# A change to a kernel

A Trainium2 kernel in raw Bass. Each change is traced through the code before it is run; then its result is given, and at the end why.

## The inputs

From the reference program:

~~~python
kernel_name = 'mk_gnn_resnorm_d2_gnn_r64_1a8d89'
~~~

The reference program's inputs, by name, type and shape:

~~~text
x: float32 [50000, 128]
src: int32 [25000]
dst: int32 [25000]
edge_attr_128: float32 [25000, 128]
L0_gnn_W1: float32 [256, 256]
L0_gnn_b1: float32 [256]
L0_gnn_W2: float32 [256, 128]
L0_gnn_b2: float32 [128]
L1_gnn_qkv_w: float32 [384, 128]
L1_gnn_qkv_b: float32 [384]
L1_gnn_out_w: float32 [128, 128]
L1_gnn_out_b: float32 [128]
~~~

## The kernel

This version passes the check below. Parts that the changes do not touch are left out, as marked.

~~~python
from contextlib import ExitStack
import concourse.bass as bass
from concourse import mybir
F32 = mybir.dt.float32
BF16 = mybir.dt.bfloat16
I32 = mybir.dt.int32
ALU = mybir.AluOpType
ACT = mybir.ActivationFunctionType
P = 128
NODES = 50000
EDGES = 25000
TILES = 4
GROUP = TILES * P
NG = -(-NODES // GROUP)
EG = -(-EDGES // GROUP)
EPAD = EG * GROUP
ET = EPAD // P
EROW = EPAD // P
HID = 256
HEADS = 8
HD = P // HEADS
EPS = 1e-5
FAR = 1.0e30
PAD_NODE = NODES
SKIP = 65536.0
ZROWS = -(-NODES // (EG * P))
ZSTEP = P * ZROWS
def build(nc, x, attr, dst_tile, next_tile, src_tile, dst_row, prev_row, first_dst, last_dst, w1, b1, w2, b2, qkv_wT, qkv_b, out_wT,
          out_b, ident_c, head_sum_c, out):
    table_d = nc.dram_tensor("table_scratch", (NODES, P), F32).ap()
    same_d = nc.dram_tensor("same_scratch", (EPAD,), BF16).ap()
    reset_d = nc.dram_tensor("reset_scratch", (EPAD,), BF16).ap()
    rcount_d = nc.dram_tensor("rcount_scratch", (EPAD,), F32).ap()
    bias_d = nc.dram_tensor("bias_scratch", (6, P), BF16).ap()
    ctx = ExitStack()
    with ctx:
        def sb(name, shape, dt=F32):
            return ctx.enter_context(nc.sbuf_tensor(name, shape, dt))
        def sem(name):
            return ctx.enter_context(nc.semaphore(name))
        ident = sb("ident", [P, P])
        head_sum = sb("head_sum", [P, P])
        w1_sb = sb("w1_sb", [P, 2, HID])
        w2_sb = sb("w2_sb", [P, 2, P])
        qkvw_sb = sb("qkvw_sb", [P, 3 * P])
        outw_sb = sb("outw_sb", [P, P])
        b1_sb = sb("b1_sb", [P, 2])
        qkvb_sb = sb("qkvb_sb", [P, 3])
        outb_bc = sb("outb_bc", [P, P])
        bias_row = sb("bias_row", [1, 2, P])
# ... lines 51 to 53 left out
        ones3 = sb("ones3", [3, P], BF16)
        one1 = sb("one1", [1, 1])
        eps = sb("eps", [P, 1])
        zeros = sb("zeros", [P, 4 * P])
        src_i = sb("src_i", [P, ET], I32)
        scatter_i = sb("scatter_i", [P, ET], I32)
        gather_i = sb("gather_i", [P, ET], I32)
        rcount_t = sb("rcount_t", [P, ET])
        start_row = sb("start_row", [1, P + 1])
        start_in = sb("start_in", [P, 1])
        needs = sb("needs", [P, 3])
        needs_i = sb("needs_i", [1, 3 * P], I32)
# ... lines 66 to 68 left out
        rows = sb("rows", [P, EG, TILES, P])
        attr_sb = sb("attr_sb", [P, 4, TILES, P])
        attr_tail = sb("attr_tail", [P, TILES, P])
        same_sb = sb("same_sb", [P, 4, GROUP], BF16)
        sumT = sb("sumT", [P, 4, GROUP])
        xn = sb("xn", [P, 4, TILES, P])
        an = sb("an", [P, 4, TILES, P])
# ... lines 76 to 89 left out
        def lend(tensor, n, cols, dt=F32, parts=P):
            flat = tensor[:, :, :, :].rearrange("p a b c -> p (a b c)")[0:parts, n * EROW:n * EROW + cols]
            return flat if dt == F32 else flat.bitcast(dt)
# ... lines 93 to 96 left out
        rcount_r = lend(x1, 0, EROW)
        dst_i, next_i = lend(x1, 1, EROW, I32), lend(x1, 2, EROW, I32)
        dst_f, next_f, inner_f, scatter_f = (lend(x1, n, EROW) for n in (3, 4, 5, 6))
        first_i, first_f, first_c = lend(x1, 7, EG, I32, NG), lend(x1, 8, EG, parts=NG), lend(x1, 9, EG, parts=NG)
        edge_end_i, edge_end = lend(o2, 0, 1, I32), lend(o2, 1, 1)
        last_i, last_f = lend(o2, 2, 1, I32, EG), lend(o2, 3, 1, parts=EG)
        base_i, base_f, base_c = lend(o2, 4, NG, I32, EG), lend(o2, 5, NG, parts=EG), lend(o2, 6, NG, parts=EG)
        zbase_i, zbase_f, zbase_c = lend(o2, 7, EG, I32, EG), lend(o2, 8, EG, parts=EG), lend(o2, 9, EG, parts=EG)
        same_bf = sb("same_bf", [P, EROW], BF16)
        reset_bf = sb("reset_bf", [P, EROW], BF16)
        rcount_l = xn[0:ET // 2, 0, 0:2, :]
        src_idx = sb("src_idx", [P, 4, TILES], I32)
        out_idx = sb("out_idx", [P, 4, TILES], I32)
        xs = attr_sb
        reset_sb = same_sb
        xsT, xdT = xT, aT
        qT, keep = hT[:, 0, 0, :], hT[:, 0, 1, :]
        qk = hT[:, 1, :, :]
# ... lines 115 to 121 left out
        rden = sb("rden", [P, TILES, HEADS])
        z3, o3 = xn, an
        xd = sb("xd", [P, 2, GROUP])
        st3 = sb("st3", [P, TILES, 6])
        mv3 = sb("mv3", [P, 4, TILES, 2])
        sd3 = sb("sd3", [P, 4, TILES])
        rs3 = sb("rs3", [P, 4, TILES])
        nb3 = sb("nb3", [P, 4, TILES])
        banks = [ctx.enter_context(nc.psum_tensor(f"bank{i}", [P, GROUP], F32)) for i in range(8)]
        names = """weights_in rows_in tiles_in attr_tail_in zeroed gate_act bias_out bias_in masks_out rcount_out rcount_in
            consts_set zeros_set iota_done gate_sp gate_dve setup_v setup_t setup_c gate
            a_T a_scan a_back a_mean
            n_T n_evac n_h n_relu n_y n_z n_stats n_aggr n_sd n_rs n_x1 n_z2 n_stats2 n_aggr2 n_sd2 n_rs2 n_nb2 n_out needs_made
            e_idx e_idx2 e_xd e_T e_evac e_q e_k e_v e_qT e_vT e_qk e_s e_mx e_keep e_drop e_rise e_decay e_prob e_pv e_den e_acc
            e_back e_rden e_attn e_attnT e_attnTs e_o e_z e_stats e_aggr e_sd e_rs e_nb e_out e_carry scattered stored needs_in""".split()
        s = {n: sem(n) for n in names}
        attr_in = [sem(f"attr_in{k}") for k in range(4)]
        zero_out = [sem(f"zero_out{k}") for k in range(4)]
        dst_in = [sem(f"dst_in{k}") for k in range(4)]
        same_in = [sem(f"same_in{k}") for k in range(4)]
        mean_out = [sem(f"mean_out{k}") for k in range(4)]
# ... lines 143 to 147 left out
        o3_out = [sem(f"o3_out{k}") for k in range(4)]
        def steps(eng, total, lag, body, begin=0):
            first = -(-(4 + lag) // 4) * 4
            last = (total - 1) // 4 * 4
            for g in range(begin, first):
                body(g, g % 4, g // 4)
            with eng.Fori(first // 4, last // 4) as i:
                for k in range(4):
                    body(i * 4 + k, k, i)
            for g in range(last, total + lag):
                body(g, g % 4, g // 4)
        def inside(g, total):
            return not isinstance(g, int) or 0 <= g < total
        def wait(eng, semaphore, value):
            if not isinstance(value, int) or value > 0:
                eng.wait_ge(semaphore, value)
        def slot_count(g, k, per, back=0):
            if isinstance(g, int):
                return ((g - k) // 4 + 1 - back) * per
            return (g - k) * (per // 4) + (1 - back) * per
        def node_base(g):
            return min(g * GROUP, NODES - GROUP) if isinstance(g, int) else g * GROUP
        def node_rows(t, g):
            return t[bass.ds(node_base(g), GROUP), :].rearrange("(p j) f -> p j f", j=TILES)
        def stand(eng, gate):
            eng.sem_inc(s[gate], 1)
        def all_uses(semaphores, total, per):
            return [(semaphores[k], slot_count((total - 1 - k) // 4 * 4 + k, k, per)) for k in range(4)]
        block = ctx.enter_context(nc.Block())
        @block.sync
        def _(sp):
            for t, src in ((cur_r, dst_row), (prev_r, prev_row)):
                sp.dma_start(t, src).then_inc(s["rows_in"], 16)
            for t, src in ((dst_i, dst_tile), (next_i, next_tile), (src_i[:, :], src_tile)):
                sp.dma_start(t, src).then_inc(s["tiles_in"], 16)
            sp.dma_start(first_i, first_dst.to_broadcast((NG, EG))).then_inc(s["needs_in"], 16)
            sp.dma_start(last_i, last_dst).then_inc(s["needs_in"], 16)
            for t, src in (
                (ident[:, :], ident_c), (head_sum[:, :], head_sum_c),
                (w1_sb[:, :, :], w1.rearrange("(c p) h -> p c h", p=P)),
                (w2_sb[:, :, :], w2.rearrange("(c p) h -> p c h", p=P)),
                (qkvw_sb[:, :], qkv_wT), (outw_sb[:, :], out_wT), (b1_sb[:, :], b1), (qkvb_sb[:, :], qkv_b),
                (outb_bc[:, :], out_b.to_broadcast((P, P))),
                (bias_row[:, 0, :], b2), (bias_row[:, 1, :], out_b),
            ):
                sp.dma_start(t, src).then_inc(s["weights_in"], 16)
            sp.wait_ge(s["zeros_set"], 2)
            full = (EDGES - (EG - 1) * GROUP) // P
            rest = EDGES - (EG - 1) * GROUP - full * P
            tail = attr[(EG - 1) * GROUP:, :]
            sp.dma_start(attr_tail[:, 0:full, :], tail[0:full * P, :].rearrange("(j p) f -> p j f", p=P))\
                .then_inc(s["attr_tail_in"], 16)
            sp.dma_start(attr_tail[0:rest, full, :], tail[full * P:full * P + rest, :])\
                .then_inc(s["attr_tail_in"], 16)
            sp.wait_ge(s["setup_v"], 9)
            sp.dma_start(same_d.rearrange("(p c) -> p c", p=P), same_bf[:, :]).then_inc(s["masks_out"], 16)
            sp.dma_start(reset_d.rearrange("(p c) -> p c", p=P), reset_bf[:, :]).then_inc(s["masks_out"], 16)
            sp.wait_ge(s["setup_v"], 14)
            sp.dma_start(rcount_d.rearrange("(p c) -> p c", p=P), rcount_r).then_inc(s["rcount_out"], 16)
            sp.wait_ge(s["rcount_out"], 16)
            sp.dma_start(rcount_l, rcount_d.rearrange("(b t p) -> t b p", b=2, p=P))\
                .then_inc(s["rcount_in"], 16)
            sp.wait_ge(s["setup_c"], 5)
            sp.dma_start(bias_d.rearrange("(a k) f -> a k f", a=1),
                         bias_part[:, :, :, :].rearrange("a k b f -> a (k b) f")).then_inc(s["bias_out"], 16)
            sp.wait_ge(s["bias_out"], 16)
            sp.dma_start(bias3[:, :, :], bias_d.rearrange("(k b) f -> k b f", b=2)).then_inc(s["bias_in"], 16)
            sp.wait_ge(s["masks_out"], 32)
            def edge_load(g, k, _=None):
                if not isinstance(g, int) or g < EG - 1:
                    wait(sp, s["a_T"], g - 3)
                    stand(sp, "gate_sp")
                    sp.dma_start(attr_sb[:, k, :, :],
                                 attr[bass.ds(g * GROUP, GROUP), :].rearrange("(j p) f -> p j f", p=P))\
                        .then_inc(attr_in[k], 16)
                if inside(g, EG):
                    wait(sp, s["a_scan"], g - 3)
                    stand(sp, "gate_sp")
                    sp.dma_start(same_sb[:, k, :],
                                 same_d[bass.ds(g * GROUP, GROUP)].unsqueeze(0).to_broadcast((P, GROUP)))\
                        .then_inc(same_in[k], 16)
            steps(sp, EG, 0, edge_load)
            sp.wait_ge(s["a_scan"], EG)
            def reset_load(g, k, _=None):
                if inside(g, EG):
                    wait(sp, s["e_keep"], g - 3)
                    stand(sp, "gate_sp")
                    sp.dma_start(reset_sb[:, k, :],
                                 reset_d[bass.ds(g * GROUP, GROUP)].unsqueeze(0).to_broadcast((P, GROUP)))\
                        .then_inc(reset_in[k], 16)
            for g in range(4):
                reset_load(g, g)
            sp.wait_ge(s["needs_made"], 1)
            def node_io(g, k, _=None):
                if inside(g, NG):
# ... lines 243 to 245 left out
                    stand(sp, "gate_sp")
                    sp.dma_start(xn[:, k, :, :], node_rows(x, g)).then_inc(node_in[k], 16)
                    sp.wait_ge(s["scattered"], need)
                    stand(sp, "gate_sp")
                    sp.dma_start(an[:, k, :, :], node_rows(table_d, g)).then_inc(node_in[k], 16)
                h, m = g - 5, (k - 5) % 4
                if inside(h, NG):
# ... lines 253 to 255 left out
                    if isinstance(h, int) and h == NG - 1:
                        sp.wait_ge(x1_out[(m - 1) % 4], slot_count(h - 1, (m - 1) % 4, 16))
                    stand(sp, "gate_sp")
                    sp.dma_start(node_rows(table_d, h), x1[:, m, :, :]).then_inc(x1_out[m], 16)
                h, m = g - 7, (k - 7) % 4
                if inside(h, NG):
                    sp.wait_ge(x1_out[m], slot_count(h, m, 16))
                    sp.sem_inc(s["stored"], 1)
                h, m = g - 8, k
                if inside(h, NG):
                    sp.wait_ge(s["n_out"], h + 1)
                    if isinstance(h, int) and h == NG - 1:
                        sp.wait_ge(o2_out[(m - 1) % 4], slot_count(h - 1, (m - 1) % 4, 16))
                    stand(sp, "gate_sp")
                    sp.dma_start(node_rows(out, h), o2[:, m, :, :]).then_inc(o2_out[m], 16)
# ... lines 271 to 273 left out
        def _(pool):
            nc.gpsimd.iota(edge_no_i, pattern=[[1, EROW]], base=0, channel_multiplier=EROW)\
                .then_inc(s["iota_done"], 1)
            nc.gpsimd.iota(edge_end_i, pattern=[[0, 1]], base=GROUP, channel_multiplier=GROUP)\
                .then_inc(s["iota_done"], 1)
            nc.gpsimd.iota(base_i, pattern=[[GROUP, NG]], base=0, channel_multiplier=0).then_inc(s["iota_done"], 1)
            nc.gpsimd.iota(zbase_i, pattern=[[ZSTEP, EG]], base=0, channel_multiplier=0).then_inc(s["iota_done"], 1)
            def scatter(target, index, source, done):
                for j in range(TILES):
                    pool.indirect_dma_start(
                        out=target, out_offset=bass.IndirectOffsetOnAxis(ap=index[:, j:j + 1], axis=0),
                        in_=source(j), in_offset=None, bounds_check=NODES - 1, oob_is_err=False,
                    ).then_inc(done, 16)
            def gather(source, index, target, done):
                for j in range(TILES):
                    pool.indirect_dma_start(
                        out=target(j), out_offset=None, in_=source,
                        in_offset=bass.IndirectOffsetOnAxis(ap=index[:, j:j + 1], axis=0),
                        bounds_check=NODES - 1, oob_is_err=False,
                    ).then_inc(done, 16)
            pool.wait_ge(s["setup_v"], 20)
            pool.wait_ge(s["needs_made"], 1)
            for g in range(EG + 2):
                k, m = g % 4, (g - 2) % 4
                if g < EG:
                    pool.wait_ge(s["a_mean"], g + 1)
                    pool.wait_ge(s["zeroed"], pool.value_load(need_zeroed[:, g:g + 1], min_val=1, max_val=EG))
                    stand(pool, "gate")
                    scatter(table_d, scatter_i[:, g * TILES:(g + 1) * TILES], lambda j: rows[:, g, j, :], mean_out[k])
                if g >= 2:
                    pool.wait_ge(mean_out[m], slot_count(g - 2, m, 64))
                    pool.sem_inc(s["scattered"], 1)
            for g in range(EG):
                pool.wait_ge(s["stored"], pool.value_load(need_stored[:, g:g + 1], min_val=1, max_val=NG))
                wait(pool, dst_in[g % 4], slot_count(g, g % 4, 64, 1))
                stand(pool, "gate")
                gather(table_d, gather_i[:, g * TILES:(g + 1) * TILES], lambda j: rows[:, g, j, :], dst_in[g % 4])
            for semaphore, count in all_uses(x1_out, NG, 16):
                pool.wait_ge(semaphore, count)
            stand(pool, "gate")
            def layer1_rows(g, k, _=None):
                if inside(g, EG):
                    wait(pool, s["e_T"], g - 3)
                    wait(pool, gathered[k], slot_count(g, k, 64, 1))
                    stand(pool, "gate")
                    nc.gpsimd.tensor_copy(src_idx[:, k, :], src_i[:, bass.ds(g * TILES, TILES)])\
                        .then_inc(s["e_idx"], 1)
                    pool.wait_ge(s["e_idx"], g + 1)
                    stand(pool, "gate")
                    gather(table_d, src_idx[:, k, :], lambda j: xs[:, k, j, :], gathered[k])
                h = g - 12
                if inside(h, EG):
                    if isinstance(h, int) and h == 0:
                        for semaphore, count in all_uses(o2_out, NG, 16):
                            pool.wait_ge(semaphore, count)
                    wait(pool, o3_out[k], slot_count(h, k, 64, 1))
                    stand(pool, "gate")
                    nc.gpsimd.tensor_copy(out_idx[:, k, :], scatter_i[:, bass.ds(h * TILES, TILES)])\
                        .then_inc(s["e_idx2"], 1)
                    pool.wait_ge(s["e_idx2"], h + 1)
                    pool.wait_ge(s["e_out"], h + 1)
                    stand(pool, "gate")
                    scatter(out, out_idx[:, k, :], lambda j: o3[:, k, j, :], o3_out[k])
            steps(pool, EG, 12, layer1_rows)
            for semaphore, count in all_uses(o3_out, EG, 64):
                pool.wait_ge(semaphore, count)
        @block.scalar
        def _(act):
            act.wait_ge(s["zeros_set"], 1)
            def zero_fill(g, k, _=None):
                if inside(g, EG):
                    if isinstance(g, int) and g == EG - 1:
                        act.wait_ge(zero_out[(k - 1) % 4], slot_count(g - 1, (k - 1) % 4, 16))
                    base = min(g * ZSTEP, NODES - ZSTEP) if isinstance(g, int) else g * ZSTEP
                    act.dma_start(table_d[bass.ds(base, ZSTEP), :].rearrange("(p a b) f -> p a (b f)", p=P, b=4),
                                  zeros[:, :].unsqueeze(1).to_broadcast((P, ZROWS // 4, 4 * P)))\
                        .then_inc(zero_out[k], 16)
                h, m = g - 3, (k - 3) % 4
                if inside(h, EG):
                    act.wait_ge(zero_out[m], slot_count(h, m, 16))
                    act.sem_inc(s["zeroed"], 1)
            steps(act, EG, 3, zero_fill)
            def node_act(g, k, _=None):
                if inside(g, NG):
                    act.wait_ge(s["n_T"], g + 1)
                    wait(act, s["n_h"], g - 1)
                    nc.scalar.activation(xT[:, k % 2, :], banks[0][:, :], ACT.Copy)
                    nc.scalar.activation(aT[:, k % 2, :], banks[1][:, :], ACT.Copy).then_inc(s["n_evac"], 1)
                h, m = g - 1, (k - 1) % 4
                if inside(h, NG):
                    act.wait_ge(s["n_h"], h + 1)
                    wait(act, s["n_y"], h - 1)
                    for c in range(2):
                        i = nc.scalar.activation(hT[:, m % 2, c, :], banks[2 + 2 * (m % 2) + c][:, :], ACT.Relu,
                                                 bias=b1_sb[:, c:c + 1])
                    i.then_inc(s["n_relu"], 1)
                h, m = g - 3, (k - 3) % 4
                if inside(h, NG):
                    act.wait_ge(s["n_aggr"], h + 1)
                    nc.scalar.activation(sd1[:, m, :], mv1[:, m, :, 1], ACT.Sqrt, bias=eps[:, :])\
                        .then_inc(s["n_sd"], 1)
                h, m = g - 5, (k - 5) % 4
                if inside(h, NG):
                    act.wait_ge(s["n_aggr2"], h + 1)
                    nc.scalar.activation(sd2[:, m, :], mv2[:, m, :, 1], ACT.Sqrt, bias=eps[:, :])\
                        .then_inc(s["n_sd2"], 1)
                h, m = g - 6, (k - 6) % 4
                if inside(h, NG):
                    act.wait_ge(s["n_nb2"], h + 1)
                    for j in range(TILES):
                        i = nc.scalar.activation(o2[:, m, j, :], o2[:, m, j, :], ACT.Identity,
                                                 bias=nb2[:, m, j:j + 1], scale=rs2[:, m, j:j + 1])
                    i.then_inc(s["n_out"], 1)
# ... lines 387 to 392 left out
            def row_copy(h, m):
                if inside(h, EG):
                    act.wait_ge(dst_in[m], slot_count(h, m, 64))
                    wait(act, s["e_T"], h - 1)
                    nc.scalar.activation(xd[:, m % 2, :],
                                         rows[:, bass.ds(h, 1), :, :].rearrange("p g j f -> p (g j f)"), ACT.Copy)\
                        .then_inc(s["e_xd"], 1)
            row_copy(0, 0)
            def edge_act(g, k, q):
# ... lines 402 to 407 left out
                if inside(g, EG):
                    act.wait_ge(s["e_T"], g + 1)
                    wait(act, s["e_v"], g - 1)
                    nc.scalar.activation(xsT[:, k % 2, :], banks[0][:, :], ACT.Copy)
                    nc.scalar.activation(xdT[:, k % 2, :], banks[1][:, :], ACT.Copy).then_inc(s["e_evac"], 1)
                h, m = g - 1, (k - 1) % 4
                if inside(h, EG):
# ... lines 415 to 423 left out
                if inside(h, EG):
                    act.wait_ge(s["e_attnT"], h + 1)
                    wait(act, s["e_o"], h)
                    nc.scalar.activation(attnT, banks[6][:, :], ACT.Copy).then_inc(s["e_attnTs"], 1)
                h, m = g - 8, k
                if inside(h, EG):
# ... lines 430 to 445 left out
        def _(dve):
            V = nc.vector
            done = [0, 0]
            def then(ins):
                done[0] += 1
                ins.then_inc(s["setup_v"], 1)
                dve.wait_ge(s["setup_v"], done[0])
            def thenc(ins):
                done[1] += 1
                ins.then_inc(s["setup_c"], 1)
                dve.wait_ge(s["setup_c"], done[1])
            V.memset(zeros[:, :], 0.0).then_inc(s["zeros_set"], 1)
            V.memset(attr_tail[:, :, :], 0.0).then_inc(s["zeros_set"], 1)
            V.memset(ones3[:, :], 1.0)
# ... lines 460 to 462 left out
            V.memset(eps[:, :], EPS).then_inc(s["consts_set"], 1)
            dve.wait_ge(s["rows_in"], 32)
            dve.wait_ge(s["iota_done"], 4)
            dve.wait_ge(s["consts_set"], 1)
# ... lines 467 to 482 left out
            then(V.reciprocal(rcount_r, count_r))
            dve.wait_ge(s["tiles_in"], 48)
            then(V.tensor_copy(dst_f, dst_i))
            then(V.tensor_copy(next_f, next_i))
# ... lines 487 to 489 left out
            then(V.tensor_scalar(gather_i[:, :], dst_f, float(NODES - 1), None, ALU.min))
            dve.wait_ge(s["needs_in"], 32)
            then(V.memset(needs[:, :], 1.0))
            then(V.tensor_copy(first_f, first_i))
# ... lines 494 to 499 left out
            then(V.tensor_scalar(base_c, base_f, last_f, None, ALU.is_le, ALU.add, accum_out=needs[0:EG, 1:2]))
            then(V.tensor_scalar(zbase_c, zbase_f, last_f, None, ALU.is_le, ALU.add, accum_out=needs[0:EG, 2:3]))
            dve.wait_ge(s["setup_t"], 3)
            V.tensor_scalar(needs_i[:, :], banks[5][0:1, 0:3 * P], 1.0, None, ALU.max).then_inc(s["needs_made"], 1)
            dve.wait_ge(s["weights_in"], 16 * 11)
            thenc(V.tensor_copy(bias_part[:, 0, :, :], bias_row[:, :, :]))
            thenc(V.tensor_tensor(bias_left[:, 0, :, :], bias_row[:, :, :], bias_part[:, 0, :, :], ALU.subtract))
            thenc(V.tensor_copy(bias_part[:, 1, :, :], bias_left[:, 0, :, :]))
            thenc(V.tensor_tensor(bias_left[:, 1, :, :], bias_left[:, 0, :, :], bias_part[:, 1, :, :], ALU.subtract))
            thenc(V.tensor_copy(bias_part[:, 2, :, :], bias_left[:, 1, :, :]))
            dve.wait_ge(s["setup_t"], 5)
            for b in range(2):
                V.tensor_copy(rcount_t[:, b * (ET // 2):(b + 1) * (ET // 2)], banks[4 + b][:, 0:ET // 2])\
                    .then_inc(s["setup_c"], 1)
            def sums(g, k, _=None):
                if inside(g, EG):
                    dve.wait_ge(s["a_T"], g + 1)
                    dve.wait_ge(same_in[k], slot_count(g, k, 16))
                    wait(dve, s["a_back"], g - 3)
                    wait(dve, s["a_scan"], g)
                    start = 0.0 if isinstance(g, int) and g == 0 else sumT[:, (k - 1) % 4, GROUP - 1:GROUP]
                    V.tensor_tensor_scan(sumT[:, k, :], same_sb[:, k, :], banks[k % 2][:, :], start,
                                         ALU.mult, ALU.add).then_inc(s["a_scan"], 1)
                h, m = g - 1, (k - 1) % 4
                if inside(h, EG):
                    dve.wait_ge(s["a_back"], h + 1)
                    for j in range(TILES):
                        i = V.tensor_scalar(rows[:, bass.ds(h, 1), j, :].rearrange("p g f -> p (g f)"),
                                            banks[2 + m % 2][:, j * P:(j + 1) * P],
                                            rcount_t[:, bass.ds(h * TILES + j, 1)], None, ALU.mult)
                    i.then_inc(s["a_mean"], 1)
            steps(dve, EG, 1, sums)
            def norm_stats(z, stats, mv, stats_done, mv_done, h):
                for j in range(TILES):
                    i = V.bn_stats(stats[:, j, :], z[:, j, :])
                i.then_inc(stats_done, 1)
                dve.wait_ge(stats_done, h + 1)
                stand(dve, "gate_dve")
                for j in range(TILES):
                    i = V.bn_aggr(mv[:, j, :], stats[:, j, :])
                i.then_inc(mv_done, 1)
            def node_dve(g, k, _=None):
                h, m = g - 2, (k - 2) % 4
                if inside(h, NG):
                    dve.wait_ge(s["n_y"], h + 1)
                    wait(dve, x1_out[m], slot_count(h, m, 16, 1))
                    V.tensor_tensor(x1[:, m, :, :].rearrange("p j f -> p (j f)"), banks[6 + m % 2][:, :],
                                    xn[:, m, :, :].rearrange("p j f -> p (j f)"), ALU.add).then_inc(s["n_z"], 1)
# ... lines 548 to 559 left out
                if inside(h, NG):
                    dve.wait_ge(s["n_x1"], h + 1)
                    wait(dve, o2_out[m], slot_count(h, m, 16, 1))
                    V.tensor_tensor(o2[:, m, :, :], x1[:, m, :, :],
                                    outb_bc[:, :].unsqueeze(1).to_broadcast((P, TILES, P)), ALU.add)\
# ... lines 565 to 575 left out
            def edge_dve(g, k, q):
# ... lines 577 to 586 left out
                if inside(h, EG):
# ... lines 588 to 592 left out
                    V.tensor_tensor(attn[:, :, :].rearrange("p j (h d) -> p (j h) d", d=HD),
                                    banks[6][:, :].rearrange("p (a d) -> p a d", d=HD),
                                    rden[:, :, :].rearrange("p j h -> p (j h)").unsqueeze(2)
                                    .to_broadcast((P, TILES * HEADS, HD)), ALU.mult).then_inc(s["e_attn"], 1)
                h, m = g - 1, (k - 1) % 4
                if inside(h, EG):
# ... lines 599 to 604 left out
                if inside(h, EG):
                    dve.wait_ge(s["e_s"], h + 1)
                    dve.wait_ge(reset_in[m], slot_count(h, m, 16))
                    wait(dve, s["e_carry"], h)
                    V.tensor_tensor_scan(mx[:, m, 1:GROUP + 1], reset_sb[:, m, :], banks[5][:, :],
                                         mx[:, m, 0:1], ALU.min, ALU.max).then_inc(s["e_mx"], 1)
                    dve.wait_ge(s["e_mx"], h + 1)
                    V.tensor_copy(mx[:, (m + 1) % 4, 0:1], mx[:, m, GROUP:GROUP + 1]).then_inc(s["e_carry"], 1)
# ... lines 613 to 648 left out
        @block.tensor
        def _(pe):
            T = nc.tensor
            pe.wait_ge(s["weights_in"], 16 * 11)
            pe.wait_ge(s["consts_set"], 1)
            pe.wait_ge(s["setup_v"], 9)
            T.transpose(banks[7][0:1, 0:P], start_r[:, EROW - 1:EROW], ident[:, :]).then_inc(s["setup_t"], 1)
            pe.wait_ge(s["setup_v"], 10)
            T.matmul(banks[6][:, 0:1], start_row[:, 0:P], one1[:, :], start=True, stop=True)\
                .then_inc(s["setup_t"], 1)
            pe.wait_ge(s["setup_v"], 29)
            for c in range(3):
                i = T.transpose(banks[5][0:1, c * P:(c + 1) * P], needs[:, c:c + 1], ident[:, :])
            i.then_inc(s["setup_t"], 1)
            pe.wait_ge(s["needs_made"], 1)
            pe.wait_ge(s["rcount_in"], 16)
            for b in range(2):
                T.transpose(banks[4 + b][:, 0:ET // 2], rcount_l[:, b, :], ident[0:ET // 2, 0:ET // 2])\
                    .then_inc(s["setup_t"], 1)
            pe.wait_ge(s["attr_tail_in"], 32)
            def edge_sums(g, k, _=None):
                if inside(g, EG):
                    last = isinstance(g, int) and g == EG - 1
                    if not last:
                        pe.wait_ge(attr_in[k], slot_count(g, k, 16))
                    wait(pe, s["a_scan"], g - 1)
                    for j in range(TILES):
                        src = attr_tail[:, j, :] if last else attr_sb[:, k, j, :]
                        i = T.transpose(banks[k % 2][:, j * P:(j + 1) * P], src, ident[:, :])
                    i.then_inc(s["a_T"], 1)
                h, m = g - 1, (k - 1) % 4
                if inside(h, EG):
                    pe.wait_ge(s["a_scan"], h + 1)
                    wait(pe, s["a_mean"], h - 1)
                    for j in range(TILES):
                        i = T.transpose(banks[2 + m % 2][:, j * P:(j + 1) * P], sumT[:, m, j * P:(j + 1) * P],
                                        ident[:, :])
                    i.then_inc(s["a_back"], 1)
            steps(pe, EG, 1, edge_sums)
            pe.wait_ge(s["a_mean"], EG)
            pe.wait_ge(s["setup_c"], 7)
            pe.wait_ge(s["bias_in"], 16)
            def node_pe(g, k, _=None):
                if inside(g, NG):
                    pe.wait_ge(node_in[k], slot_count(g, k, 32))
                    wait(pe, s["n_evac"], g)
                    for src, bank in ((xn, 0), (an, 1)):
                        for j in range(TILES):
                            i = T.transpose(banks[bank][:, j * P:(j + 1) * P], src[:, k, j, :], ident[:, :])
                    i.then_inc(s["n_T"], 1)
                h, m = g - 1, (k - 1) % 4
                if inside(h, NG):
                    pe.wait_ge(s["n_evac"], h + 1)
                    wait(pe, s["n_relu"], h - 1)
                    for c in range(2):
                        bank = banks[2 + 2 * (m % 2) + c]
                        T.matmul(bank[:, :], w1_sb[:, 0, c * P:(c + 1) * P], xT[:, m % 2, :], start=True, stop=False)
                        i = T.matmul(bank[:, :], w1_sb[:, 1, c * P:(c + 1) * P], aT[:, m % 2, :],
                                     start=False, stop=True)
                    i.then_inc(s["n_h"], 1)
                h, m = g - 2, (k - 2) % 4
                if inside(h, NG):
                    pe.wait_ge(s["n_relu"], h + 1)
                    wait(pe, s["n_z"], h - 1)
                    bank = banks[6 + m % 2]
                    T.matmul(bank[:, :], ones3[:, :], bias3[:, 0, :].unsqueeze(1).to_broadcast((3, TILES, P)),
                             start=True, stop=False)
                    for j in range(TILES):
                        for c in range(2):
                            i = T.matmul(bank[:, j * P:(j + 1) * P], hT[:, m % 2, c, j * P:(j + 1) * P],
                                         w2_sb[:, c, :], start=False, stop=(c == 1 and j == TILES - 1))
                    i.then_inc(s["n_y"], 1)
            steps(pe, NG, 2, node_pe)
            pe.wait_ge(s["n_z"], NG)
            pe.wait_ge(s["n_relu"], NG)
            def edge_pe(g, k, _=None):
                if inside(g, EG):
                    pe.wait_ge(gathered[k], slot_count(g, k, 64))
                    wait(pe, s["e_evac"], g)
                    for j in range(TILES):
# ... lines 729 to 778 left out
def kernel(x, src, dst, edge_attr_128, L0_gnn_W1, L0_gnn_b1, L0_gnn_W2, L0_gnn_b2, L1_gnn_qkv_w, L1_gnn_qkv_b,
# ... lines 780 to 783 left out
    src, dst = np.asarray(src), np.asarray(dst)
# ... lines 785 to 792 left out
        "dst_tile": dst_p.reshape(ET, P).T, "next_tile": next_p.reshape(ET, P).T, "src_tile": src_p.reshape(ET, P).T,
# ... lines 794 to 804 left out
    args = {k: nc.dram_tensor(k, v.shape, mybir.dt.from_np(v.dtype), kind="ExternalInput").ap()
            for k, v in ins.items()}
    out = nc.dram_tensor("out", (NODES, P), F32, kind="ExternalOutput").ap()
# ... lines 808 to 811 left out
~~~

## The check

Each version is built for the chip and then run in the instruction-level simulator with its race detector on. The run must end, and the outputs must be finite and agree with the reference within bounds. A version can fail by a data race, a semaphore race, a deadlock, NaN or inf, wrong values, a read of memory that it has not written, or a refusal by the build. The simulator fills memory that was never written with NaN and refuses most reads of bytes that still belong to an earlier tile.

## Change 1, to the kernel above

~~~diff
--- before.py
+++ after.py
@@ -25,6 +25,8 @@
 SKIP = 65536.0
 ZROWS = -(-NODES // (EG * P))
 ZSTEP = P * ZROWS
+ZFIRST = 10
+ZEARLY = ZFIRST + EG // 2
 def build(nc, x, attr, dst_tile, next_tile, src_tile, dst_row, prev_row, first_dst, last_dst, w1, b1, w2, b2, qkv_wT, qkv_b, out_wT,
           out_b, ident_c, head_sum_c, out):
     table_d = nc.dram_tensor("table_scratch", (NODES, P), F32).ap()
@@ -69,7 +71,7 @@
         rows = sb("rows", [P, EG, TILES, P])
         attr_sb = sb("attr_sb", [P, 4, TILES, P])
         attr_tail = sb("attr_tail", [P, TILES, P])
-        same_sb = sb("same_sb", [P, 4, GROUP], BF16)
+        reset_sb = sb("reset_sb", [P, 4, GROUP], BF16)
         sumT = sb("sumT", [P, 4, GROUP])
         xn = sb("xn", [P, 4, TILES, P])
         an = sb("an", [P, 4, TILES, P])
@@ -105,10 +107,10 @@
         same_bf = sb("same_bf", [P, EROW], BF16)
         reset_bf = sb("reset_bf", [P, EROW], BF16)
         rcount_l = xn[0:ET // 2, 0, 0:2, :]
+        same_sb = an[:, 3, :, :].rearrange("p j f -> p (j f)").bitcast(BF16).rearrange("p (a e) -> p a e", e=GROUP)
         src_idx = sb("src_idx", [P, 4, TILES], I32)
         out_idx = sb("out_idx", [P, 4, TILES], I32)
         xs = attr_sb
-        reset_sb = same_sb
         xsT, xdT = xT, aT
         qT, keep = hT[:, 0, 0, :], hT[:, 0, 1, :]
         qk = hT[:, 1, :, :]
@@ -122,21 +124,23 @@
         rden = sb("rden", [P, TILES, HEADS])
         z3, o3 = xn, an
         xd = sb("xd", [P, 2, GROUP])
+        same_row = xd[0:1, :, :].rearrange("p a e -> p (a e)").bitcast(BF16).rearrange("p (a e) -> p a e", e=GROUP)
         st3 = sb("st3", [P, TILES, 6])
         mv3 = sb("mv3", [P, 4, TILES, 2])
         sd3 = sb("sd3", [P, 4, TILES])
         rs3 = sb("rs3", [P, 4, TILES])
         nb3 = sb("nb3", [P, 4, TILES])
         banks = [ctx.enter_context(nc.psum_tensor(f"bank{i}", [P, GROUP], F32)) for i in range(8)]
-        names = """weights_in rows_in tiles_in attr_tail_in zeroed gate_act bias_out bias_in masks_out rcount_out rcount_in
+        names = """weights_in ident_in bias_row_in zero_first rows_in tiles_in attr_tail_in zeroed gate_act bias_out bias_in masks_out rcount_out rcount_in
             consts_set zeros_set iota_done gate_sp gate_dve setup_v setup_t setup_c gate
-            a_T a_scan a_back a_mean
+            a_T a_same a_scan a_back a_mean a_mean_act
             n_T n_evac n_h n_relu n_y n_z n_stats n_aggr n_sd n_rs n_x1 n_z2 n_stats2 n_aggr2 n_sd2 n_rs2 n_nb2 n_out needs_made
             e_idx e_idx2 e_xd e_T e_evac e_q e_k e_v e_qT e_vT e_qk e_s e_mx e_keep e_drop e_rise e_decay e_prob e_pv e_den e_acc
             e_back e_rden e_attn e_attnT e_attnTs e_o e_z e_stats e_aggr e_sd e_rs e_nb e_out e_carry scattered stored needs_in""".split()
         s = {n: sem(n) for n in names}
         attr_in = [sem(f"attr_in{k}") for k in range(4)]
-        zero_out = [sem(f"zero_out{k}") for k in range(4)]
+        zero_out = [sem(f"zero_out{k}") for k in range(2)]
+        zero_late = [sem(f"zero_late{k}") for k in range(4)]
         dst_in = [sem(f"dst_in{k}") for k in range(4)]
         same_in = [sem(f"same_in{k}") for k in range(4)]
         mean_out = [sem(f"mean_out{k}") for k in range(4)]
@@ -169,6 +173,10 @@
             return min(g * GROUP, NODES - GROUP) if isinstance(g, int) else g * GROUP
         def node_rows(t, g):
             return t[bass.ds(node_base(g), GROUP), :].rearrange("(p j) f -> p j f", j=TILES)
+        def node_zeros(g, k):
+            per = ZSTEP // GROUP
+            assert ZSTEP % GROUP == 0 and 4 % per == 0
+            return g // per + 1 if isinstance(g, int) else (g - k) // per + k // per + 1
         def stand(eng, gate):
             eng.sem_inc(s[gate], 1)
         def all_uses(semaphores, total, per):
@@ -178,19 +186,31 @@
         def _(sp):
             for t, src in ((cur_r, dst_row), (prev_r, prev_row)):
                 sp.dma_start(t, src).then_inc(s["rows_in"], 16)
-            for t, src in ((dst_i, dst_tile), (next_i, next_tile), (src_i[:, :], src_tile)):
-                sp.dma_start(t, src).then_inc(s["tiles_in"], 16)
-            sp.dma_start(first_i, first_dst.to_broadcast((NG, EG))).then_inc(s["needs_in"], 16)
-            sp.dma_start(last_i, last_dst).then_inc(s["needs_in"], 16)
-            for t, src in (
-                (ident[:, :], ident_c), (head_sum[:, :], head_sum_c),
-                (w1_sb[:, :, :], w1.rearrange("(c p) h -> p c h", p=P)),
-                (w2_sb[:, :, :], w2.rearrange("(c p) h -> p c h", p=P)),
-                (qkvw_sb[:, :], qkv_wT), (outw_sb[:, :], out_wT), (b1_sb[:, :], b1), (qkvb_sb[:, :], qkv_b),
-                (outb_bc[:, :], out_b.to_broadcast((P, P))),
-                (bias_row[:, 0, :], b2), (bias_row[:, 1, :], out_b),
-            ):
-                sp.dma_start(t, src).then_inc(s["weights_in"], 16)
+            sp.dma_start(ident[:, :], ident_c).then_inc(s["ident_in"], 16)
+            def attr_load(g, k):
+                wait(sp, s["a_T"], g - 3)
+                stand(sp, "gate_sp")
+                sp.dma_start(attr_sb[:, k, :, :],
+                             attr[bass.ds(g * GROUP, GROUP), :].rearrange("(j p) f -> p j f", p=P))\
+                    .then_inc(attr_in[k], 16)
+            for g in range(4):
+                attr_load(g, g)
+            sp.wait_ge(s["setup_v"], 5)
+            sp.dma_start(same_d.rearrange("(p c) -> p c", p=P), same_bf[:, :]).then_inc(s["masks_out"], 16)
+            sp.dma_start(reset_d.rearrange("(p c) -> p c", p=P), reset_bf[:, :]).then_inc(s["masks_out"], 16)
+            sp.wait_ge(s["setup_v"], 14)
+            sp.dma_start(rcount_d.rearrange("(p c) -> p c", p=P), rcount_r).then_inc(s["rcount_out"], 16)
+            sp.wait_ge(s["masks_out"], 32)
+            def mask_load(g, k):
+                wait(sp, s["a_T"], g - 3)
+                stand(sp, "gate_sp")
+                sp.dma_start(same_row[:, k, :], same_d[bass.ds(g * GROUP, GROUP)].unsqueeze(0))\
+                    .then_inc(same_in[k], 16)
+            for g in range(4):
+                mask_load(g, g)
+            sp.wait_ge(s["rcount_out"], 16)
+            sp.dma_start(rcount_l, rcount_d.rearrange("(b t p) -> t b p", b=2, p=P))\
+                .then_inc(s["rcount_in"], 16)
             sp.wait_ge(s["zeros_set"], 2)
             full = (EDGES - (EG - 1) * GROUP) // P
             rest = EDGES - (EG - 1) * GROUP - full * P
@@ -199,35 +219,17 @@
                 .then_inc(s["attr_tail_in"], 16)
             sp.dma_start(attr_tail[0:rest, full, :], tail[full * P:full * P + rest, :])\
                 .then_inc(s["attr_tail_in"], 16)
-            sp.wait_ge(s["setup_v"], 9)
-            sp.dma_start(same_d.rearrange("(p c) -> p c", p=P), same_bf[:, :]).then_inc(s["masks_out"], 16)
-            sp.dma_start(reset_d.rearrange("(p c) -> p c", p=P), reset_bf[:, :]).then_inc(s["masks_out"], 16)
-            sp.wait_ge(s["setup_v"], 14)
-            sp.dma_start(rcount_d.rearrange("(p c) -> p c", p=P), rcount_r).then_inc(s["rcount_out"], 16)
-            sp.wait_ge(s["rcount_out"], 16)
-            sp.dma_start(rcount_l, rcount_d.rearrange("(b t p) -> t b p", b=2, p=P))\
-                .then_inc(s["rcount_in"], 16)
             sp.wait_ge(s["setup_c"], 5)
             sp.dma_start(bias_d.rearrange("(a k) f -> a k f", a=1),
                          bias_part[:, :, :, :].rearrange("a k b f -> a (k b) f")).then_inc(s["bias_out"], 16)
+            def edge_load(g, k, _=None):
+                if not isinstance(g, int) or 4 <= g < EG - 1:
+                    attr_load(g, k)
+                if not isinstance(g, int) or 4 <= g < EG:
+                    mask_load(g, k)
+            steps(sp, EG, 0, edge_load)
             sp.wait_ge(s["bias_out"], 16)
             sp.dma_start(bias3[:, :, :], bias_d.rearrange("(k b) f -> k b f", b=2)).then_inc(s["bias_in"], 16)
-            sp.wait_ge(s["masks_out"], 32)
-            def edge_load(g, k, _=None):
-                if not isinstance(g, int) or g < EG - 1:
-                    wait(sp, s["a_T"], g - 3)
-                    stand(sp, "gate_sp")
-                    sp.dma_start(attr_sb[:, k, :, :],
-                                 attr[bass.ds(g * GROUP, GROUP), :].rearrange("(j p) f -> p j f", p=P))\
-                        .then_inc(attr_in[k], 16)
-                if inside(g, EG):
-                    wait(sp, s["a_scan"], g - 3)
-                    stand(sp, "gate_sp")
-                    sp.dma_start(same_sb[:, k, :],
-                                 same_d[bass.ds(g * GROUP, GROUP)].unsqueeze(0).to_broadcast((P, GROUP)))\
-                        .then_inc(same_in[k], 16)
-            steps(sp, EG, 0, edge_load)
-            sp.wait_ge(s["a_scan"], EG)
             def reset_load(g, k, _=None):
                 if inside(g, EG):
                     wait(sp, s["e_keep"], g - 3)
@@ -246,6 +248,10 @@
                     stand(sp, "gate_sp")
                     sp.dma_start(xn[:, k, :, :], node_rows(x, g)).then_inc(node_in[k], 16)
                     sp.wait_ge(s["scattered"], need)
+                    stand(sp, "gate_sp")
+                    sp.wait_ge(s["zeroed"], node_zeros(g, k))
+                    if isinstance(g, int) and g == 3:
+                        sp.wait_ge(s["a_scan"], EG)
                     stand(sp, "gate_sp")
                     sp.dma_start(an[:, k, :, :], node_rows(table_d, g)).then_inc(node_in[k], 16)
                 h, m = g - 5, (k - 5) % 4
@@ -297,6 +303,7 @@
                 k, m = g % 4, (g - 2) % 4
                 if g < EG:
                     pool.wait_ge(s["a_mean"], g + 1)
+                    pool.wait_ge(s["a_mean_act"], g + 1)
                     pool.wait_ge(s["zeroed"], pool.value_load(need_zeroed[:, g:g + 1], min_val=1, max_val=EG))
                     stand(pool, "gate")
                     scatter(table_d, scatter_i[:, g * TILES:(g + 1) * TILES], lambda j: rows[:, g, j, :], mean_out[k])
@@ -339,21 +346,68 @@
                 pool.wait_ge(semaphore, count)
         @block.scalar
         def _(act):
+            for t, src in ((dst_i, dst_tile), (next_i, next_tile), (src_i[:, :], src_tile)):
+                act.dma_start(t, src).then_inc(s["tiles_in"], 16)
+            act.dma_start(first_i, first_dst.to_broadcast((NG, EG))).then_inc(s["needs_in"], 16)
+            act.dma_start(last_i, last_dst).then_inc(s["needs_in"], 16)
+            act.dma_start(bias_row[:, 0, :], b2).then_inc(s["bias_row_in"], 16)
+            act.dma_start(bias_row[:, 1, :], out_b).then_inc(s["bias_row_in"], 16)
             act.wait_ge(s["zeros_set"], 1)
-            def zero_fill(g, k, _=None):
+            act.wait_ge(s["rows_in"], 32)
+            def zero_fill(z, done):
+                base = min(z * ZSTEP, NODES - ZSTEP) if isinstance(z, int) else z * ZSTEP
+                act.dma_start(table_d[bass.ds(base, ZSTEP), :].rearrange("(p a b) f -> p a (b f)", p=P, b=4),
+                              zeros[:, :].unsqueeze(1).to_broadcast((P, ZROWS // 4, 4 * P))).then_inc(done, 16)
+            for z in range(ZFIRST):
+                zero_fill(z, s["zero_first"])
+            for t, src in (
+                (w1_sb[:, :, :], w1.rearrange("(c p) h -> p c h", p=P)),
+                (w2_sb[:, :, :], w2.rearrange("(c p) h -> p c h", p=P)),
+                (head_sum[:, :], head_sum_c), (qkvw_sb[:, :], qkv_wT), (outw_sb[:, :], out_wT),
+                (b1_sb[:, :], b1), (qkvb_sb[:, :], qkv_b), (outb_bc[:, :], out_b.to_broadcast((P, P))),
+            ):
+                act.dma_start(t, src).then_inc(s["weights_in"], 16)
+            act.wait_ge(s["setup_c"], 7)
+            def mean_act(g, k, _=None):
+                if k % 2 == 1 and (not isinstance(g, int) or g < EG):
+                    slot = k // 2
+                    if not isinstance(g, int) or g >= 4:
+                        act.wait_ge(zero_out[slot], slot_count(g, k, 16, 1))
+                        act.sem_inc(s["zeroed"], 1)
+                    z = (g - k) // 2 + slot + ZFIRST
+                    zero_fill(z, zero_out[slot])
                 if inside(g, EG):
-                    if isinstance(g, int) and g == EG - 1:
-                        act.wait_ge(zero_out[(k - 1) % 4], slot_count(g - 1, (k - 1) % 4, 16))
-                    base = min(g * ZSTEP, NODES - ZSTEP) if isinstance(g, int) else g * ZSTEP
-                    act.dma_start(table_d[bass.ds(base, ZSTEP), :].rearrange("(p a b) f -> p a (b f)", p=P, b=4),
-                                  zeros[:, :].unsqueeze(1).to_broadcast((P, ZROWS // 4, 4 * P)))\
-                        .then_inc(zero_out[k], 16)
-                h, m = g - 3, (k - 3) % 4
-                if inside(h, EG):
-                    act.wait_ge(zero_out[m], slot_count(h, m, 16))
+                    act.wait_ge(s["a_T"], g + 1)
+                    wait(act, s["a_scan"], g - 1)
+                    nc.scalar.activation(same_sb[:, k % 2, :], banks[4 + k % 2][:, :], ACT.Copy)\
+                        .then_inc(s["a_same"], 1)
+                h, m = g - 1, (k - 1) % 4
+                if inside(h, EG):
+                    act.wait_ge(s["a_back"], h + 1)
+                    for j in range(TILES // 2, TILES):
+                        i = nc.scalar.activation(rows[:, bass.ds(h, 1), j, :].rearrange("p g f -> p (g f)"),
+                                                 banks[6 + m % 2][:, j * P:(j + 1) * P], ACT.Copy,
+                                                 scale=rcount_t[:, bass.ds(h * TILES + j, 1)])
+                    i.then_inc(s["a_mean_act"], 1)
+            act.wait_ge(s["zero_first"], 16 * ZFIRST)
+            act.sem_inc(s["zeroed"], ZFIRST)
+            steps(act, EG, 1, mean_act)
+            for slot in range(2):
+                act.wait_ge(zero_out[slot], slot_count(EG // 4 * 4 - 4 + 2 * slot + 1, 2 * slot + 1, 16))
+                act.sem_inc(s["zeroed"], 1)
+            def late_fill(z):
+                n = z - ZEARLY
+                if n - 3 >= 0:
+                    act.wait_ge(zero_late[(n - 3) % 4], ((n - 3) // 4 + 1) * 16)
                     act.sem_inc(s["zeroed"], 1)
-            steps(act, EG, 3, zero_fill)
+                if z < EG:
+                    if z == EG - 1:
+                        act.wait_ge(zero_late[(n - 1) % 4], ((n - 1) // 4 + 1) * 16)
+                    zero_fill(z, zero_late[n % 4])
             def node_act(g, k, _=None):
+                if isinstance(g, int) and ZEARLY + 2 * g < EG + 3:
+                    late_fill(ZEARLY + 2 * g)
+                    late_fill(ZEARLY + 2 * g + 1)
                 if inside(g, NG):
                     act.wait_ge(s["n_T"], g + 1)
                     wait(act, s["n_h"], g - 1)
@@ -500,8 +554,8 @@
             then(V.tensor_scalar(base_c, base_f, last_f, None, ALU.is_le, ALU.add, accum_out=needs[0:EG, 1:2]))
             then(V.tensor_scalar(zbase_c, zbase_f, last_f, None, ALU.is_le, ALU.add, accum_out=needs[0:EG, 2:3]))
             dve.wait_ge(s["setup_t"], 3)
-            V.tensor_scalar(needs_i[:, :], banks[5][0:1, 0:3 * P], 1.0, None, ALU.max).then_inc(s["needs_made"], 1)
-            dve.wait_ge(s["weights_in"], 16 * 11)
+            V.tensor_scalar(needs_i[:, :], banks[7][0:1, 0:3 * P], 1.0, None, ALU.max).then_inc(s["needs_made"], 1)
+            dve.wait_ge(s["bias_row_in"], 32)
             thenc(V.tensor_copy(bias_part[:, 0, :, :], bias_row[:, :, :]))
             thenc(V.tensor_tensor(bias_left[:, 0, :, :], bias_row[:, :, :], bias_part[:, 0, :, :], ALU.subtract))
             thenc(V.tensor_copy(bias_part[:, 1, :, :], bias_left[:, 0, :, :]))
@@ -509,21 +563,20 @@
             thenc(V.tensor_copy(bias_part[:, 2, :, :], bias_left[:, 1, :, :]))
             dve.wait_ge(s["setup_t"], 5)
             for b in range(2):
-                V.tensor_copy(rcount_t[:, b * (ET // 2):(b + 1) * (ET // 2)], banks[4 + b][:, 0:ET // 2])\
+                V.tensor_copy(rcount_t[:, b * (ET // 2):(b + 1) * (ET // 2)], banks[6][:, b * P:b * P + ET // 2])\
                     .then_inc(s["setup_c"], 1)
             def sums(g, k, _=None):
                 if inside(g, EG):
-                    dve.wait_ge(s["a_T"], g + 1)
-                    dve.wait_ge(same_in[k], slot_count(g, k, 16))
+                    dve.wait_ge(s["a_same"], g + 1)
                     wait(dve, s["a_back"], g - 3)
                     wait(dve, s["a_scan"], g)
                     start = 0.0 if isinstance(g, int) and g == 0 else sumT[:, (k - 1) % 4, GROUP - 1:GROUP]
-                    V.tensor_tensor_scan(sumT[:, k, :], same_sb[:, k, :], banks[k % 2][:, :], start,
+                    V.tensor_tensor_scan(sumT[:, k, :], same_sb[:, k % 2, :], banks[k % 2][:, :], start,
                                          ALU.mult, ALU.add).then_inc(s["a_scan"], 1)
                 h, m = g - 1, (k - 1) % 4
                 if inside(h, EG):
                     dve.wait_ge(s["a_back"], h + 1)
-                    for j in range(TILES):
+                    for j in range(TILES // 2):
                         i = V.tensor_scalar(rows[:, bass.ds(h, 1), j, :].rearrange("p g f -> p (g f)"),
                                             banks[2 + m % 2][:, j * P:(j + 1) * P],
                                             rcount_t[:, bass.ds(h * TILES + j, 1)], None, ALU.mult)
@@ -649,7 +702,7 @@
         @block.tensor
         def _(pe):
             T = nc.tensor
-            pe.wait_ge(s["weights_in"], 16 * 11)
+            pe.wait_ge(s["ident_in"], 16)
             pe.wait_ge(s["consts_set"], 1)
             pe.wait_ge(s["setup_v"], 9)
             T.transpose(banks[7][0:1, 0:P], start_r[:, EROW - 1:EROW], ident[:, :]).then_inc(s["setup_t"], 1)
@@ -658,12 +711,11 @@
                 .then_inc(s["setup_t"], 1)
             pe.wait_ge(s["setup_v"], 29)
             for c in range(3):
-                i = T.transpose(banks[5][0:1, c * P:(c + 1) * P], needs[:, c:c + 1], ident[:, :])
+                i = T.transpose(banks[7][0:1, c * P:(c + 1) * P], needs[:, c:c + 1], ident[:, :])
             i.then_inc(s["setup_t"], 1)
-            pe.wait_ge(s["needs_made"], 1)
             pe.wait_ge(s["rcount_in"], 16)
             for b in range(2):
-                T.transpose(banks[4 + b][:, 0:ET // 2], rcount_l[:, b, :], ident[0:ET // 2, 0:ET // 2])\
+                T.transpose(banks[6][:, b * P:b * P + ET // 2], rcount_l[:, b, :], ident[0:ET // 2, 0:ET // 2])\
                     .then_inc(s["setup_t"], 1)
             pe.wait_ge(s["attr_tail_in"], 32)
             def edge_sums(g, k, _=None):
@@ -674,18 +726,23 @@
                     wait(pe, s["a_scan"], g - 1)
                     for j in range(TILES):
                         src = attr_tail[:, j, :] if last else attr_sb[:, k, j, :]
-                        i = T.transpose(banks[k % 2][:, j * P:(j + 1) * P], src, ident[:, :])
-                    i.then_inc(s["a_T"], 1)
+                        T.transpose(banks[k % 2][:, j * P:(j + 1) * P], src, ident[:, :])
+                    pe.wait_ge(same_in[k], slot_count(g, k, 16))
+                    T.matmul(banks[4 + k % 2][:, :], ones3[0:1, :], same_row[:, k, :], start=True, stop=True)\
+                        .then_inc(s["a_T"], 1)
                 h, m = g - 1, (k - 1) % 4
                 if inside(h, EG):
                     pe.wait_ge(s["a_scan"], h + 1)
                     wait(pe, s["a_mean"], h - 1)
-                    for j in range(TILES):
-                        i = T.transpose(banks[2 + m % 2][:, j * P:(j + 1) * P], sumT[:, m, j * P:(j + 1) * P],
+                    wait(pe, s["a_mean_act"], h - 1)
+                    for j in range(TILES):
+                        i = T.transpose(banks[2 + 4 * (j // 2) + m % 2][:, j * P:(j + 1) * P], sumT[:, m, j * P:(j + 1) * P],
                                         ident[:, :])
                     i.then_inc(s["a_back"], 1)
             steps(pe, EG, 1, edge_sums)
             pe.wait_ge(s["a_mean"], EG)
+            pe.wait_ge(s["a_mean_act"], EG)
+            pe.wait_ge(s["weights_in"], 16 * 8)
             pe.wait_ge(s["setup_c"], 7)
             pe.wait_ge(s["bias_in"], 16)
             def node_pe(g, k, _=None):
~~~

### Trace

1. Hunks in order.
- Constants `ZFIRST = 10`, `ZEARLY = 10 + 49//2 = 34`. Here NG=98, EG=49, EROW=ET=196, ZROWS=8, ZSTEP=1024.
- `reset_sb` becomes a tensor, `same_sb` a bf16 view of `an[:, 3]`, `same_row` a bf16 view of `xd[0:1]`.
- Semaphores added: `ident_in`, `bias_row_in`, `zero_first`, `a_same`, `a_mean_act`, `zero_late`. `zero_out` shrinks to 2.
- `node_zeros` is added.
- SP: setup DMAs are reordered, `masks_out` is gated at `setup_v` 5, masks load one row, and the `a_scan` wait moves to node 3.
- Pool also waits on `a_mean_act`.
- ACT: issues setup loads, zero fills in three phases, copies the mask out of banks 4/5, and scales half of the means from banks 6/7.
- DVE: `needs_i` from bank 7, `rcount_t` from bank 6, half of the means.
- PE: a mask matmul into banks 4/5, back-transposes split over 2/3 and 6/7.

2. Views. `an[:, 3]` holds 4*128*4 = 2048 bytes per partition, which is 2 x 512 bf16, matching `same_sb[:, k % 2, :]`. `xd[0:1]` holds 2*512*4 = 4096 bytes, which is 4 x 512 bf16, matching `same_row[:, k, :]`. The new `reset_sb` has the size of the removed tensor, so SBUF does not grow.

3. Mask path. SP writes `same_row[:, k, :]` after `masks_out` 32, so `same_d` has landed. Slot reuse waits `a_T >= g-3`. `a_T` now sits on the matmul that reads the slot, so at g=4 the wait of 1 covers group 0; at g=48 it is 45, covering group 44. The four `attr` transposes precede that matmul, and the Trainium skill's tensor engine page says that MATMULs complete in program order, so `attr_sb` is covered too. `edge_load` does nothing for g 0..3, runs 4..47 in the loop, and at 48 loads only the mask.

4. Does the matmul have legal, written operands? `ones3[0:1, :]` is a 1x128 bf16 stationary operand and the moving one is 1x512 bf16; the output is 512 fp32, one bank. `ones3` is set before `eps`, whose increment PE waits for with `pe.wait_ge(s["consts_set"], 1)`. This closes.

5. Reuse of banks 4/5 and `same_sb`. For g=2, PE waits `a_scan >= 1`. Scan 0 waited `a_same >= 1`, so ACT's read of bank 4 is over. ACT at g=2 also waits `a_scan >= 1`, so scan 0 has read `same_sb[:, 0]`. Scan g waits `a_same >= g+1`, and ACT raised that after `a_T >= g+1`, so the scan is still ordered behind the transposes into banks 0/1. At g=48 the same counts are 47 and 49.

6. Means. PE at h writes banks 2+h%2 (j 0,1) and 6+h%2 (j 2,3), after both `a_mean` and `a_mean_act` reach h-1, which covers h-2. DVE reads only 2/3 and ACT only 6/7, so no bank is read by two engines. Pool waits both counts before the scatter of `rows`. `rcount_t` is visible to ACT by `act.wait_ge(s["setup_c"], 7)`: 5 `thenc` plus 2 copies.

7. Setup banks. Bank 7 held the `start_r` transpose; the `needs` transposes overwrite it after `setup_v` 29. Bank 6 held the `start_row` matmul; the rcount transposes come after the same wait and use columns 0..97 and 128..225. PE no longer waits `needs_made`, but it now writes bank 6 while DVE may read bank 7. DVE copies `rcount_t` out of bank 6 only after `setup_t` 5. The first back-transposes into bank 6 follow `a_scan` 1, which follows `a_same` 1 and thus `setup_c` 7. Bank 7 is next written at h=1, after `a_scan` 2, later on DVE than the `needs_i` read.

8. Is there a circular wait? ACT at g needs `a_T` g+1 and `a_scan` g-1, then `a_back` g. PE supplies `a_T` g+1 from `a_scan` g-1, then `a_back` g from `a_scan` g. DVE scan g needs `a_same` g+1, then the mean g-1 needs `a_back` g. Each count comes from an earlier trip or an earlier point in the same one. In setup, ACT issues its `tiles_in`, `needs_in` and `bias_row_in` loads before waiting, and SP issues rcount and tail before `setup_c` 5. Nothing closes a loop.

9. Zero counts. `zero_first` has ten DMAs and is waited at 160, its full sum. In `mean_act`, odd k issues z: g=1→10, 3→11, 5→12, 7→13, then 2i+10+slot up to i=11, giving 32 and 33. At g=5 the wait is 16; in the loop it is 16i with i fills issued. The two closing waits are 192 each, 12 fills per slot. `zeroed` is 10+22+2 = 34.

10. Late fills run in `node_act` for g=0..8, all unrolled since `first` is 12 at lag 6. Each z≥37 adds one: z=37..51 gives 15, so 49. `zero_late[n%4]` is reused only after n-4 was waited at trip n-1. z=48 (n=14) waits fill 13 at 64, which is fills 1, 5, 9, 13.

11. Can fill 48, based at 48976, overwrite scattered rows? A scatter needing only 48 is released by `late_fill(50)`, after fill 48 was issued but not by its completion. The old `zero_fill` had the same relation: `zeroed` reached 48 at g=50, after issue at g=48. This edge is not weakened, though in time the fill moves nearer to the last scatters. Node 95's write-back follows ACT instructions behind the wait for fill 48.

12. Can pool starve? Only the last scatters need late fills, and ACT reaches those by finishing nodes 0..7, which need only the first scatters. `node_zeros(97)` = 49, and node g lies in fill g//2.

13. SP's removed `a_scan` EG wait. `xn[:, 0]` still holds `rcount_l`, but SP has passed `a_T` 45, behind the rcount transposes. `an[:, 3]` is loaded first at g=3, unrolled, behind `sp.wait_ge(s["a_scan"], EG)`. `reset_sb` is no longer shared.

14. Weights: eight loads, and PE waits 128 after the edge phase. ACT's `b1_sb` read follows `n_h` and DVE's `outb_bc` follows `n_y`, both behind PE's wait.

15. Which DVE step makes `same_bf` and `reset_bf`, checked now at `setup_v` 5, is left out. So are the other `lend` lines that might touch `attr_sb`, now loaded at the start. The `//` on loop expressions rests on the builder. `ACT.Copy` with a per-partition scale fits the scale operand that the Trainium skill's ScalarE page describes.

16. Forecast: no printed line yields a fault. The riskiest new access is the mask living in `an[:, 3]`, closed by the `a_scan` EG wait at g == 3. The remaining doubt is `setup_v` 5 and the overlap of fill 48.

Verdict before the run: it passes the check (chance of passing: 73 in 100).

### Result

The version passed the check.

## Why change 1 passed

A near version failed with a data race:

~~~text
PsumBankConflict: PSUM bank conflict (core 0): Activation READ(bank2) and the earlier DVE READ(bank2) both use PSUM bank 2, partitions 0-31, and nothing orders them: the earlier instruction is DVE instruction #48 and engine Activation is only synchronized with DVE instructions through #45.
[cut]
~~~

From that version to this one:

~~~diff
--- before.py
+++ after.py
@@ -387,5 +387,5 @@
                     for j in range(TILES // 2, TILES):
                         i = nc.scalar.activation(rows[:, bass.ds(h, 1), j, :].rearrange("p g f -> p (g f)"),
-                                                 banks[2 + m % 2][:, j * P:(j + 1) * P], ACT.Copy,
+                                                 banks[6 + m % 2][:, j * P:(j + 1) * P], ACT.Copy,
                                                  scale=rcount_t[:, bass.ds(h * TILES + j, 1)])
                     i.then_inc(s["a_mean_act"], 1)
@@ -737,5 +737,5 @@
                     wait(pe, s["a_mean_act"], h - 1)
                     for j in range(TILES):
-                        i = T.transpose(banks[2 + m % 2][:, j * P:(j + 1) * P], sumT[:, m, j * P:(j + 1) * P],
+                        i = T.transpose(banks[2 + 4 * (j // 2) + m % 2][:, j * P:(j + 1) * P], sumT[:, m, j * P:(j + 1) * P],
                                         ident[:, :])
                     i.then_inc(s["a_back"], 1)
~~~

The easiest place to break is the split of the mean scaling between two engines. After `a_back`, DVE scales `range(TILES // 2)` and ACT scales `range(TILES // 2, TILES)`. Both wait only for `a_back >= h + 1`, and nothing orders one engine's reads against the other's.

In the near version both halves lay in `banks[2 + m % 2]`. Its message names an Activation read and a DVE read of bank 2, with Activation synchronized with DVE only through #45. DVE #48 is likely one of the mean reads.

Disjoint columns did not help. The message states the rule by bank and partitions 0-31, and the Trainium skill's PSUM page agrees: two engines on one bank and quadrant collide, reads against reads included.

Here the transposes go to `banks[2 + 4 * (j // 2) + m % 2]`: j 0 and 1 to banks 2/3, j 2 and 3 to 6/7. ACT reads `banks[6 + m % 2]`, DVE `banks[2 + m % 2]`. PE reuses either pair only after `a_mean` and `a_mean_act` reach h-1. DVE's setup read of bank 6 comes before, through `setup_c` and the scan. The simulator's pass does not settle a chip run, which is not run.

The trace in hindsight. The forecast was right. Step 6 decided it: it gives DVE banks 2/3 and ACT banks 6/7 in the mean phase, with both counts guarding reuse.

Step 6 is true for the means that its heading names, and its words "no bank is read by two engines" must not be read more widely. Bank 6 is read by DVE for `rcount_t` in setup and later by ACT; step 7 supplies the order. DVE also reads banks 0/1 in the scan and ACT reads 4/5, so "DVE reads only 2/3 and ACT only 6/7" holds for the means alone.

Step 16 put the riskiest access in `an[:, 3]`; the near run shows the bank split was the closer risk. Step 12's answer and step 15's `setup_v` 5 rested on left-out lines. The pass settles the starving and `setup_v` 5 for this run and these inputs, as it does step 11's overlap of fill 48.

To carry over. When a change splits the evacuation of one PSUM tile between ACT and DVE after a single semaphore, check that the halves lie in different banks (or quadrants), since disjoint columns of one bank still conflict even when both engines only read.
